# A change to a kernel

A Trainium2 kernel in Tile for eight cores. Each change is traced through the code before it is run; then its result is given, and at the end why.

## The reference

~~~python
import numpy as np
import jax
import jax.numpy as jnp
def _softmax(x, axis=-1):
    return jax.nn.softmax(x, axis=axis)
def _gelu(x):
    return jax.nn.gelu(x, approximate=True)
def _silu(x):
    return jax.nn.silu(x)
def _sigmoid(x):
    return jax.nn.sigmoid(x)
def _layernorm(x, axis=-1, eps=1e-5):
    m = jnp.mean(x, axis=axis, keepdims=True)
    v = jnp.var(x, axis=axis, keepdims=True)
    return (x - m) / jnp.sqrt(v + eps)
def _scatter_add(tgt, idx, src, axis=0):
    return tgt.at[idx].add(src)
def _segment_sum(src, seg, n):
    return jax.ops.segment_sum(src, seg, n)
kernel_name = 'mk_adj_resnorm_d1_adj_1024_4cbaf3'
def setup_float32(seed: int = 0):
    np.random.seed(seed)
    _w = jnp.asarray
    def _rec_inputs():
        import jax
        import jax.numpy as jnp
        _gk = jax.random.key(0)
        x = -0.0002928 + 1 * jax.random.normal(jax.random.fold_in(_gk, 1), (4096, 1024), jnp.float32)
        _w = (1.0 + jnp.arange(4096, dtype=jnp.float32)) ** -0.5
        _w = _w / _w.mean()
        _pij = jnp.clip(0.0078125 * _w[:, None] * _w[None, :], 0.0, 1.0)
        _a = jax.random.uniform(jax.random.fold_in(_gk, 2), (4096, 4096)) < _pij
        _af = _a.astype(jnp.float32)
        adj = _af
        return x, adj
    x, adj = _rec_inputs()
    def _L0_gnn_setup():
        import jax, jax.numpy as jnp
        import numpy as np
        N = 4096
        D_IN = 1024
        H = 16
        DH = D_IN // H
        ALPHA = 0.2
        MASK_VAL = -65500.0
        key = jax.random.key(0)
        ks = jax.random.split(key, 7)
        x = jax.random.normal(ks[0], (N, D_IN), dtype=jnp.float32)
        adj = jax.random.randint(ks[1], (N, N), 0, 2).astype(jnp.float32)
        s = 1.0 / np.sqrt(D_IN)
        W_seq = jax.random.normal(ks[2], (D_IN, D_IN), dtype=jnp.float32) * s
        a1 = jax.random.normal(ks[3], (DH,), dtype=jnp.float32) / np.sqrt(DH)
        a2 = jax.random.normal(ks[4], (DH,), dtype=jnp.float32) / np.sqrt(DH)
        W_out = jax.random.normal(ks[5], (D_IN, D_IN), dtype=jnp.float32) * s
        b_out = jax.random.normal(ks[6], (D_IN,), dtype=jnp.float32) * 0.01
        return {'x': x, 'adj': adj, 'W_seq': W_seq, 'a1': a1, 'a2': a2, 'W_out': W_out, 'b_out': b_out}
    _L0_gnn_all = _L0_gnn_setup()
    _L0_gnn_in = {k: v for k, v in _L0_gnn_all.items() if k in ('W_seq', 'a1', 'a2', 'W_out', 'b_out', )}
    del _L0_gnn_all
    return {
        "x": x,
        "adj": adj,
        "L0_gnn_W_seq": _L0_gnn_in["W_seq"],
        "L0_gnn_a1": _L0_gnn_in["a1"],
        "L0_gnn_a2": _L0_gnn_in["a2"],
        "L0_gnn_W_out": _L0_gnn_in["W_out"],
        "L0_gnn_b_out": _L0_gnn_in["b_out"],
    }
def reference_float32(x, adj, L0_gnn_W_seq, L0_gnn_a1, L0_gnn_a2, L0_gnn_W_out, L0_gnn_b_out):
    import jax
    import jax.numpy as jnp
    def _L0_gnn_ref(x, adj, W_seq, a1, a2, W_out, b_out):
        import jax, jax.numpy as jnp
        import numpy as np
        N = 4096
        D_IN = 1024
        H = 16
        DH = D_IN // H
        ALPHA = 0.2
        MASK_VAL = -65500.0
        seq = (x @ W_seq).reshape(N, H, DH)
        score1 = jnp.einsum('nhd,d->hn', seq, a1)
        score2 = jnp.einsum('nhd,d->hn', seq, a2)
        scores = score1[:, :, None] + score2[:, None, :]
        scores = jax.nn.leaky_relu(scores, negative_slope=ALPHA)
        scores = scores + (1.0 - adj)[None, :, :] * MASK_VAL
        attn = jax.nn.softmax(scores, axis=-1)
        hidden = jnp.einsum('hij,jhd->ihd', attn, seq).reshape(N, D_IN)
        hidden = hidden @ W_out + b_out
        return jax.nn.elu(hidden)
    x = _layernorm(x + _L0_gnn_ref(x, adj, L0_gnn_W_seq, L0_gnn_a1, L0_gnn_a2, L0_gnn_W_out, L0_gnn_b_out), axis=-1)
    return x
_drawn_inputs = setup_float32
def setup_float32(seed=0):
    import zlib
    import numpy as np
    out = dict(_drawn_inputs(seed))
    spreads = {}
    factors = {'L0_gnn_b_out': 6.155}
    for name, (base, spread) in spreads.items():
        noise = np.random.default_rng([zlib.crc32(name.encode()), seed]).standard_normal(out[name].shape)
        drawn = base * np.exp(spread * noise) if base else spread * noise
        out[name] = jnp.asarray(drawn.astype(out[name].dtype))
    for name, factor in factors.items():
        out[name] = (out[name] * factor).astype(out[name].dtype)
    return out
def setup_inputs():
    return {k: jnp.asarray(v).astype(jnp.bfloat16) for k, v in setup_float32(0).items()}
def reference(**inputs):
    out = reference_float32(**{k: v.astype(jnp.float32) for k, v in inputs.items()})
    return jax.tree.map(lambda v: v.astype(jnp.bfloat16), out)
~~~

## The kernel

This version passes the check below.

~~~python
from contextlib import ExitStack
from concourse import bass, mybir
from concourse import replica_groups as RG
from concourse.libnrt import PhysicalAddress, get_dma_mask_from_physical
from concourse.masks import make_identity
A = mybir.ActivationFunctionType
O = mybir.AluOpType
AX = mybir.AxisListType
BF = mybir.dt.bfloat16
F32 = mybir.dt.float32
P = 128
H = 16
DH = 64
E1 = 65
NG = 4
HG = H // NG
VW = HG * E1
GW = 4 * (VW + HG) + 2 * (VW + HG)
def input_shard_spec():
    return {"adj": (("core_a", "core_b", "hbm"), None)}
def kernel(tc, ins, outs):
    nc = tc.nc
    x, adj = ins["x"], ins["adj"]
    wseq, wout = ins["L0_gnn_W_seq"], ins["L0_gnn_W_out"]
    a1, a2, bout = ins["L0_gnn_a1"], ins["L0_gnn_a2"], ins["L0_gnn_b_out"]
    out = outs[0]
    groups = [list(range(8))]
    es = ExitStack()
    with es:
        keep = es.enter_context(tc.sbuf_pool(name="keep", bufs=1))
        ident = keep.tile([P, P], BF, name="ident")
        make_identity(nc, ident[:])
        xs = keep.tile([P, 4, 1024], BF, name="xs")
        bo = keep.tile([1, 1024], BF, name="bo")
        ones = keep.tile([1, P], BF, name="ones")
        R16 = keep.tile([P, 4, H], BF, name="R16")
        s1k = keep.tile([P, 4, H], F32, name="s1k")
        hidT = keep.tile([P, 8, 512], BF, name="hidT")
        adjD = keep.tile([P, 4, 5, 512], BF, name="adjD")
        adjX = keep.tile([P, 4, 3, 512], BF, name="adjX")
        An = keep.tile([P, 4, 4, 3, P], BF, name="An")
        Vs = [keep.tile([P, 8, GW], BF, name=f"V{g}") for g in range(NG)]
        rpool = es.enter_context(tc.sbuf_pool(name="rpool", bufs=3))
        psR = es.enter_context(tc.psum_pool(name="psR", bufs=1))
        nc.vector.memset(ones[:], 1.0)
        def vviews(g):
            full = Vs[g][:]
            V = full[:, :, 0:4 * VW].rearrange("p r (t h e) -> p r t h e", t=4, e=E1)
            o = 4 * VW
            C = full[:, :, o:o + 4 * HG].rearrange("p r (t h) -> p r t h", t=4)
            o += 4 * HG
            nC = full[:, :, o:o + 2 * HG].rearrange("p r (t h) -> p r t h", t=2)
            o += 2 * HG
            Vp = full[:, :, o:o + 2 * VW].rearrange("p r (t h e) -> p r t h e", t=2, e=E1)
            return V, C, nC, Vp
        def make_R(h):
            pr = psR.tile([P, 512], F32, name="pr")
            for t in range(4):
                nc.tensor.matmul(pr[:, t * P:(t + 1) * P], R16[:, t, h:h + 1].broadcast_to([P, P]), ident[:], start=True, stop=True)
            rb = rpool.tile([P, 512], BF, name="rb")
            nc.scalar.copy(rb[:], pr[:])
            return rb
        with (
            tc.sbuf_pool(name="pre", bufs=1) as pre,
            tc.sbuf_pool(name="prew", bufs=2) as prew,
            tc.psum_pool(name="psT", bufs=3) as psT,
            tc.psum_pool(name="psS", bufs=3) as psS,
        ):
            av = pre.tile([P, 2, DH], BF, name="av")
            xT = pre.tile([P, 8, 512], BF, name="xT")
            wv = wseq.rearrange("(k p) c -> p k c", p=P)
            pid = nc.sync.partition_id()
            Wg = []
            for g in range(NG):
                w_t = prew.tile([P, 8, 256], BF, name="w_t")
                nc.scalar.dma_start(out=w_t[:], in_=wv[:, :, g * 256:(g + 1) * 256])
                Wg.append(w_t)
                if g == 0:
                    nc.scalar.dma_start(out=av[:, 0, :], in_=a1[None, :].broadcast_to([P, DH]))
                    nc.scalar.dma_start(out=av[:, 1, :], in_=a2[None, :].broadcast_to([P, DH]))
            for t in range(4):
                nc.sync.dma_start(out=xs[:, t, :], in_=x[bass.ds(pid * 512 + t * P, P), :])
            adv = adj.rearrange("(t p) (q c) -> p t q c", p=P, q=4)
            stg = []
            for q in range(4):
                st = prew.tile([P, 4, 5, P], BF, name="stg")
                nc.sync.dma_start(out=An[:, :, q, 0:2, :].rearrange("p t j c -> p t (j c)"), in_=adv[:, :, q, 0:256])
                nc.sync.dma_start(out=st[:, :, 0:2, :].rearrange("p t j c -> p t (j c)"), in_=adv[:, :, q, 256:512])
                nc.sync.dma_start(out=An[:, :, q, 2, :], in_=adv[:, :, q, 512:640])
                nc.sync.dma_start(out=st[:, :, 2:5, :].rearrange("p t j c -> p t (j c)"), in_=adv[:, :, q, 640:1024])
                stg.append(st)
            nc.sync.dma_start(out=bo[:], in_=bout[None, :])
            for t in range(4):
                pt = psT.tile([P, 8, P], BF, name="pt")
                for k in range(8):
                    nc.tensor.transpose(pt[:, k, :], xs[:, t, k * P:(k + 1) * P], ident[:])
                if t % 2:
                    nc.scalar.copy(xT[:, :, t * P:(t + 1) * P], pt[:])
                else:
                    nc.vector.tensor_copy(xT[:, :, t * P:(t + 1) * P], pt[:])
            incs = []
            with tc.collective(replica_groups=groups, shared_outs=[v[:] for v in Vs], sems=NG) as cc:
                for g in range(NG):
                    mine = pre.tile([P, GW], BF, name=f"mine{g}")
                    Vm = mine[:, 0:4 * VW].rearrange("p (t h e) -> p t h e", t=4, e=E1)
                    o = 4 * VW
                    Cm = mine[:, o:o + 4 * HG].rearrange("p (t h) -> p t h", t=4)
                    o += 4 * HG
                    nCm = mine[:, o:o + 2 * HG].rearrange("p (t h) -> p t h", t=2)
                    o += 2 * HG
                    Vp = mine[:, o:o + 2 * VW].rearrange("p (t h e) -> p t h e", t=2, e=E1)
                    pss = []
                    for th in range(2):
                        ps = psS.tile([P, 2, HG, DH], F32, name="ps")
                        pss.append(ps)
                        for t2 in range(2):
                            t = th * 2 + t2
                            for k in range(8):
                                nc.tensor.matmul(
                                    ps[:, t2].rearrange("p h e -> p (h e)"), xT[:, k, t * P:(t + 1) * P],
                                    Wg[g][:, k, :], start=(k == 0), stop=(k == 7))
                    for w in (1, 0):
                        for th in range(2):
                            ps = pss[th]
                            tsl = slice(th * 2, th * 2 + 2)
                            psf = ps[:].rearrange("p t h e -> p (t h) e")
                            tmp = prew.tile([P, 2 * HG, DH], F32, name="tmp")
                            nc.vector.tensor_tensor(tmp[:], psf, av[:, w:w + 1, :].broadcast_to([P, 2 * HG, DH]), op=O.mult)
                            if w == 0:
                                s1v = s1k[:, tsl, g * HG:(g + 1) * HG]
                                nc.vector.tensor_reduce(out=s1v, in_=tmp[:].rearrange("p (t h) e -> p t h e", t=2), op=O.add, axis=AX.X)
                                nc.scalar.activation(R16[:, tsl, g * HG:(g + 1) * HG], s1v, A.Exp, scale=0.8)
                                continue
                            s2 = prew.tile([P, 2, HG], F32, name="s2")
                            Bf = prew.tile([P, 2, HG], F32, name="Bf")
                            nc.vector.tensor_reduce(out=s2[:].rearrange("p t h -> p (t h)"), in_=tmp[:], op=O.add, axis=AX.X)
                            nc.scalar.activation(Bf[:], s2[:], A.Exp)
                            nc.scalar.activation(Cm[:, tsl, :], s2[:], A.Exp, scale=-0.8)
                            nc.scalar.copy(Vm[:, tsl, :, DH], Bf[:])
                            for t2 in range(2):
                                nc.vector.tensor_tensor(
                                    Vm[:, th * 2 + t2, :, 0:DH], ps[:, t2],
                                    Bf[:, t2, :, None].broadcast_to([P, HG, DH]), op=O.mult)
                            if th == 0:
                                nc.gpsimd.tensor_scalar(nCm, Cm[:, 0:2, :], -1.0, None, op0=O.mult)
                                for t2 in range(2):
                                    nc.gpsimd.tensor_tensor(Vp[:, t2], Vm[:, t2], Cm[:, t2, :, None].broadcast_to([P, HG, E1]), op=O.mult)
                    incs.append(cc.remote_dma_broadcast_einops(Vs[g][:], mine[:], remote_sem=cc.sems[g], repeat="R p f -> S p R f"))
                for g in range(NG):
                    cc.wait_inc(cc.sems[g], incs[g], acquire=[Vs[g][:]])
            rbs = {}
            for q in range(4):
                for dst, src, n, eng in ((adjD[:, q, 0:2], stg[q][:, :, 0:2, :], 2, 0), (adjD[:, q, 2:4], stg[q][:, :, 2:4, :], 2, 0),
                                         (adjD[:, q, 4:5], stg[q][:, :, 4:5, :], 1, 0), (adjX[:, q, 0:2], An[:, :, q, 0:2, :], 2, 0),
                                         (adjX[:, q, 2:3], An[:, :, q, 2:3, :], 1, 0)):
                    pt = psT.tile([P, 2, 4, P], BF, name="pt")
                    for jj in range(n):
                        for t in range(4):
                            nc.tensor.transpose(pt[:, jj, t, :], src[:, t, jj, :], ident[:])
                    nc.scalar.copy(dst.rearrange("p a (t i) -> p a t i", t=4), pt[:, 0:n])
            for h in range(3):
                rbs[h] = make_R(h)
        with (
            tc.sbuf_pool(name="work", bufs=4, reuse_waits="tile") as work,
            tc.sbuf_pool(name="xw", bufs=6, reuse_waits="tile") as xw,
            tc.psum_pool(name="psA", bufs=2, reuse_waits="tile") as psA,
            tc.psum_pool(name="psX", bufs=3, reuse_waits="tile") as psX,
            tc.psum_pool(name="psH", bufs=2, reuse_waits="tile") as psH,
        ):
            for h in range(H):
                g, hh = divmod(h, HG)
                V, C, nC, Vp = vviews(g)
                rb = rbs[h] if h in rbs else make_R(h)
                dg = work.tile([P, 4, P], BF, name="dg")
                nc.vector.tensor_tensor(dg[:], rb[:].rearrange("p (t i) -> p t i", t=4), ident[:, None, :].broadcast_to([P, 4, P]), op=O.mult)
                acc = psA.tile([P, 4, E1], F32, name="acc")
                state = {"n": 0}
                total = 44 * 4
                def mm(stat, mov):
                    for ib in range(4):
                        n = state["n"]
                        state["n"] += 1
                        nc.tensor.matmul(acc[:, ib, :], stat[:, ib * P:(ib + 1) * P], mov, start=(n == 0), stop=(n == total - 1))
                late = []
                for q in range(4):
                    xt = []
                    for xi, (r, t) in enumerate(((2 * q, 0), (2 * q, 1), (2 * q + 1, 0))):
                        rm = psX.tile([P, 512], F32, name="rm")
                        for ib in range(4):
                            nc.tensor.matmul(rm[:, ib * P:(ib + 1) * P], An[:, ib, q, xi, :], dg[:, ib, :], start=True, stop=True)
                        Tx = xw.tile([P, 512], BF, name="Tx")
                        nc.scalar.activation(Tx[:], rm[:], A.Relu, bias=nC[:, r, t, hh:hh + 1])
                        xt.append((Tx, r, t, xi))
                    T = work.tile([P, 5, 512], BF, name="T")
                    dj = ((2 * q + 1, 2), (2 * q + 1, 3), (2 * q, 2), (2 * q, 3), (2 * q + 1, 1))
                    slots = (3, 4, 0, 1, 2)
                    for (r, t), s in zip(dj, slots):
                        nc.vector.tensor_scalar(T[:, s, :], rb[:], C[:, r, t, hh:hh + 1], None, op0=O.max)
                        if s == 4:
                            nc.gpsimd.tensor_tensor(T[:, 3:5], T[:, 3:5], adjD[:, q, 3:5], op=O.mult)
                    nc.vector.tensor_tensor(T[:, 0:3], T[:, 0:3], adjD[:, q, 0:3], op=O.mult)
                    for Tx, r, t, xi in xt:
                        mm(adjX[:, q, xi, :], Vp[:, r, t, hh, :])
                    for r, t, s in ((2 * q, 2, 0), (2 * q, 3, 1), (2 * q + 1, 1, 2)):
                        mm(T[:, s, :], V[:, r, t, hh, :])
                    for Tx, r, t, xi in xt:
                        mm(Tx[:], V[:, r, t, hh, :])
                    for a in late:
                        mm(*a)
                    late = [(T[:, s, :], V[:, 2 * q + 1, t, hh, :]) for t, s in ((2, 3), (3, 4))]
                for a in late:
                    mm(*a)
                rec = work.tile([P, 4], F32, name="rec")
                nc.vector.reciprocal(rec[:], acc[:, :, DH])
                if h % 2 == 0:
                    hid = work.tile([P, 4, 2, DH], BF, name="hid")
                for ib in range(4):
                    nc.scalar.activation(hid[:, ib, h % 2, :], acc[:, ib, 0:DH], A.Copy, scale=rec[:, ib:ib + 1])
                if h % 2 == 1:
                    ph = psH.tile([P, 4, P], BF, name="ph")
                    for ib in range(4):
                        nc.tensor.transpose(ph[:, ib, :], hid[:, ib].rearrange("p a e -> p (a e)"), ident[:])
                    nc.scalar.copy(hidT[:, h // 2, :], ph[:].rearrange("p t i -> p (t i)"))
        with (
            tc.sbuf_pool(name="tail", bufs=2) as tail,
            tc.psum_pool(name="psO", bufs=2) as psO,
        ):
            wo = Vs[0][:].rearrange("p r f -> p (r f)")[:, 0:8192].rearrange("p (k c) -> p k c", k=8)
            nc.sync.dma_start(out=wo, in_=wout.rearrange("(k p) c -> p k c", p=P))
            ob = adjX[:].rearrange("p q j i -> p (q j i)")[:, 0:4096].rearrange("p (t c) -> p t c", t=4)
            Gs = [Vs[g][:].rearrange("p r f -> p (r f)")[:, 0:8192].rearrange("p (r c) -> p r c", r=8) for g in (1, 2, 3)]
            Gs.append(adjD[:].rearrange("p q j i -> p (q j i)")[:, 0:8192].rearrange("p (r c) -> p r c", r=8))
            mh = tail.tile([P, 1], F32, name="mh")
            nc.gpsimd.memset(mh[:], -0.5)
            for ib in range(4):
                po = psO.tile([P, 2, 512], F32, name="po")
                for c in range(2):
                    nc.tensor.matmul(po[:, c, :], ones[:], bo[:, c * 512:(c + 1) * 512], start=True, stop=False)
                    for k in range(8):
                        nc.tensor.matmul(po[:, c, :], hidT[:, k, ib * P:(ib + 1) * P], wo[:, k, c * 512:(c + 1) * 512], start=False, stop=(k == 7))
                pof = po[:].rearrange("p a b -> p (a b)")
                ex = tail.tile([P, 1024], BF, name="ex")
                z = tail.tile([P, 1024], F32, name="z")
                st = tail.tile([P, 2, 6], F32, name="st")
                mv_ = tail.tile([P, 2], F32, name="mv_")
                sd = tail.tile([P, 1], F32, name="sd")
                rs = tail.tile([P, 1], F32, name="rs")
                nm = tail.tile([P, 1], F32, name="nm")
                nc.scalar.activation(ex[:], pof, A.Exp)
                nc.vector.scalar_tensor_tensor(z[:], pof, 0.0, xs[:, ib, :], op0=O.max, op1=O.add)
                nc.vector.scalar_tensor_tensor(z[:], ex[:], 1.0, z[:], op0=O.min, op1=O.add)
                for c in range(2):
                    nc.vector.bn_stats(out=st[:, c, :], in_=z[:, c * 512:(c + 1) * 512])
                nc.vector.bn_aggr(out=mv_[:], in_=st[:])
                nc.vector.tensor_scalar(sd[:], mv_[:, 1:2], 1e-5, None, op0=O.add)
                nc.gpsimd.tensor_tensor(rs[:], sd[:], mh[:], op=O.pow)
                nc.vector.scalar_tensor_tensor(nm[:], mv_[:, 0:1], -1.0, rs[:], op0=O.mult, op1=O.mult)
                nc.scalar.activation(ob[:, ib, :], z[:], A.Identity, scale=rs[:], bias=nm[:])
            ov = out.rearrange("(r t p) c -> p r t c", p=P, t=4)
            with tc.collective(replica_groups=groups, shared_outs=Gs, sems=4) as cc:
                for arm in tc.SwitchCoreId([mybir.EngineType.Pool], n=128):
                    rank = arm.logical % 8
                    base = arm.logical - rank
                    tgt = RG.logical_to_physical_core_id(base, arm.node_id_4)
                    pa = PhysicalAddress.from_phys(tgt, node_id=arm.node_id_4)
                    if rank == 0:
                        cc.wait_entry_barrier(synchronizes=Gs)
                        tot = 0
                        for r in range(1, 8):
                            src = RG.logical_to_physical_core_id(base + r, arm.node_id_4)
                            tot += get_dma_mask_from_physical(src, tgt).bit_count()
                        for ib in range(4):
                            cc.wait_inc(cc.sems[ib], tot, acquire=[Gs[ib]])
                    else:
                        mask = get_dma_mask_from_physical(arm.pa.phys, tgt)
                        for ib in range(4):
                            cc.remote_dma(Gs[ib][:, rank, :], ob[:, ib, :], remote_sem=cc.sems[ib], pid=pa.pnc, routing_id=pa.rid, dma_engine_mask=mask)
            n = 0
            for ib in range(4):
                for r in range(8):
                    src = ob[:, ib, :] if r == 0 else Gs[ib][:, r, :]
                    (nc.sync if n % 2 == 0 else nc.scalar).dma_start(out=ov[:, r, ib, :], in_=src)
                    n += 1
~~~

## The check

Each version is built for the chip and then run in the instruction-level simulator with its race detector on. The run must end, and the outputs must be finite and agree with the reference within bounds. A version can fail by a data race, a semaphore race, a deadlock, NaN or inf, wrong values, a read of memory that it has not written, or a refusal by the build. The simulator fills memory that was never written with NaN and refuses most reads of bytes that still belong to an earlier tile. Tile gives a tile its slot at its first write; tiles of one tag take their slots in the order in which the code first writes them, while other ready work may be reordered; a deadlock over slots is found when the kernel is built.

## Change 1, to the kernel above

~~~diff
--- before.py
+++ after.py
@@ -35,6 +35,7 @@
         ones = keep.tile([1, P], BF, name="ones")
         R16 = keep.tile([P, 4, H], BF, name="R16")
         s1k = keep.tile([P, 4, H], F32, name="s1k")
+        Wa = keep.tile([P, 8, 32], BF, name="Wa")
         hidT = keep.tile([P, 8, 512], BF, name="hidT")
         adjD = keep.tile([P, 4, 5, 512], BF, name="adjD")
         adjX = keep.tile([P, 4, 3, 512], BF, name="adjX")
@@ -62,104 +63,119 @@
             return rb
         with (
             tc.sbuf_pool(name="pre", bufs=1) as pre,
-            tc.sbuf_pool(name="prew", bufs=2) as prew,
+            tc.sbuf_pool(name="prem", bufs=1) as prem,
             tc.psum_pool(name="psT", bufs=3) as psT,
             tc.psum_pool(name="psS", bufs=3) as psS,
+            tc.psum_pool(name="psW", bufs=1) as psW,
         ):
-            av = pre.tile([P, 2, DH], BF, name="av")
-            xT = pre.tile([P, 8, 512], BF, name="xT")
+            stg = [pre.tile([P, 4, 5, P], BF, name=f"stg{q}") for q in range(2)]
+            W = pre.tile([P, NG, 8, 256], BF, name="W")
+            abd = pre.tile([P, 2, 2], BF, name="abd")
+            Bf = pre.tile([P, 4, H], F32, name="Bf")
+            xT = hidT
+            WT = adjD[:].rearrange("p q j i -> p (q j i)")[:, 0:8192].rearrange("p (c k) -> p c k", c=8)
             wv = wseq.rearrange("(k p) c -> p k c", p=P)
             pid = nc.sync.partition_id()
-            Wg = []
             for g in range(NG):
-                w_t = prew.tile([P, 8, 256], BF, name="w_t")
-                nc.scalar.dma_start(out=w_t[:], in_=wv[:, :, g * 256:(g + 1) * 256])
-                Wg.append(w_t)
-                if g == 0:
-                    nc.scalar.dma_start(out=av[:, 0, :], in_=a1[None, :].broadcast_to([P, DH]))
-                    nc.scalar.dma_start(out=av[:, 1, :], in_=a2[None, :].broadcast_to([P, DH]))
+                nc.scalar.dma_start(out=W[:, g], in_=wv[:, :, g * 256:(g + 1) * 256])
+            nc.vector.memset(abd[:], 0.0)
+            for w, aw in ((0, a1), (1, a2)):
+                for hh in range(2):
+                    nc.gpsimd.dma_start(out=abd[hh * DH:(hh + 1) * DH, hh, w:w + 1], in_=aw[:, None])
             for t in range(4):
                 nc.sync.dma_start(out=xs[:, t, :], in_=x[bass.ds(pid * 512 + t * P, P), :])
             adv = adj.rearrange("(t p) (q c) -> p t q c", p=P, q=4)
-            stg = []
             for q in range(4):
-                st = prew.tile([P, 4, 5, P], BF, name="stg")
+                st = stg[q % 2]
                 nc.sync.dma_start(out=An[:, :, q, 0:2, :].rearrange("p t j c -> p t (j c)"), in_=adv[:, :, q, 0:256])
                 nc.sync.dma_start(out=st[:, :, 0:2, :].rearrange("p t j c -> p t (j c)"), in_=adv[:, :, q, 256:512])
                 nc.sync.dma_start(out=An[:, :, q, 2, :], in_=adv[:, :, q, 512:640])
                 nc.sync.dma_start(out=st[:, :, 2:5, :].rearrange("p t j c -> p t (j c)"), in_=adv[:, :, q, 640:1024])
-                stg.append(st)
-            nc.sync.dma_start(out=bo[:], in_=bout[None, :])
+                if q == 1:
+                    nc.sync.dma_start(out=bo[:], in_=bout[None, :])
+            flip = [0]
+            def pcopy(dst, src):
+                flip[0] ^= 1
+                if flip[0]:
+                    nc.scalar.copy(dst, src)
+                else:
+                    nc.vector.tensor_copy(dst, src)
+            psw = psW.tile([P, 8, 8, 4], F32, name="psw")
+            for g in range(NG):
+                for c2 in range(2):
+                    pt = psT.tile([P, 8, P], BF, name="pt")
+                    for k in range(8):
+                        nc.tensor.transpose(pt[:, k, :], W[:, g, k, c2 * P:(c2 + 1) * P], ident[:])
+                    c = g * 2 + c2
+                    pcopy(WT[:, c, :].rearrange("p (k j) -> p k j", k=8), pt[:])
+                    for k in range(8):
+                        nc.tensor.matmul(psw[:, k, c, :], WT[:, c, k * P:(k + 1) * P], abd[:].rearrange("p a b -> p (a b)"), start=True, stop=True)
+            nc.vector.tensor_copy(Wa[:], psw[:].rearrange("p k c j -> p k (c j)"))
             for t in range(4):
                 pt = psT.tile([P, 8, P], BF, name="pt")
                 for k in range(8):
                     nc.tensor.transpose(pt[:, k, :], xs[:, t, k * P:(k + 1) * P], ident[:])
-                if t % 2:
-                    nc.scalar.copy(xT[:, :, t * P:(t + 1) * P], pt[:])
-                else:
-                    nc.vector.tensor_copy(xT[:, :, t * P:(t + 1) * P], pt[:])
+                pcopy(xT[:, :, t * P:(t + 1) * P], pt[:])
+            pssc = psS.tile([P, 4, H, 2], F32, name="ps")
+            for t in range(4):
+                for k in range(8):
+                    nc.tensor.matmul(pssc[:, t].rearrange("p h w -> p (h w)"), xT[:, k, t * P:(t + 1) * P], Wa[:, k, :], start=(k == 0), stop=(k == 7))
+            s1v = pssc[:, :, :, 0]
+            s2v = pssc[:, :, :, 1]
+            nc.scalar.activation(Bf[:], s2v, A.Exp)
+            mines = []
+            for g in range(NG):
+                mine = prem.tile([P, GW], BF, name=f"mine{g}")
+                Vm = mine[:, 0:4 * VW].rearrange("p (t h e) -> p t h e", t=4, e=E1)
+                o = 4 * VW
+                Cm = mine[:, o:o + 4 * HG].rearrange("p (t h) -> p t h", t=4)
+                o += 4 * HG
+                nCm = mine[:, o:o + 2 * HG].rearrange("p (t h) -> p t h", t=2)
+                o += 2 * HG
+                Vp = mine[:, o:o + 2 * VW].rearrange("p (t h e) -> p t h e", t=2, e=E1)
+                hs = slice(g * HG, (g + 1) * HG)
+                nc.scalar.activation(Cm, s2v[:, :, hs], A.Exp, scale=-0.8)
+                nc.scalar.copy(Vm[:, :, :, DH], Bf[:, :, hs])
+                nc.gpsimd.tensor_scalar(nCm, Cm[:, 0:2, :], -1.0, None, op0=O.mult)
+                mines.append((mine, Vm, Cm, Vp, hs))
+            nc.scalar.activation(R16[:], s1v, A.Exp, scale=0.8)
+            nc.scalar.copy(s1k[:], s1v)
+            def adjT(q):
+                st = stg[q % 2]
+                for dst, src, n in ((adjD[:, q, 0:2], st[:, :, 0:2, :], 2), (adjD[:, q, 2:4], st[:, :, 2:4, :], 2),
+                                    (adjD[:, q, 4:5], st[:, :, 4:5, :], 1), (adjX[:, q, 0:2], An[:, :, q, 0:2, :], 2),
+                                    (adjX[:, q, 2:3], An[:, :, q, 2:3, :], 1)):
+                    pt = psT.tile([P, 2, 4, P], BF, name="pt")
+                    for jj in range(n):
+                        for t in range(4):
+                            nc.tensor.transpose(pt[:, jj, t, :], src[:, t, jj, :], ident[:])
+                    pcopy(dst.rearrange("p a (t i) -> p a t i", t=4), pt[:, 0:n])
+            rbs = {}
             incs = []
             with tc.collective(replica_groups=groups, shared_outs=[v[:] for v in Vs], sems=NG) as cc:
                 for g in range(NG):
-                    mine = pre.tile([P, GW], BF, name=f"mine{g}")
-                    Vm = mine[:, 0:4 * VW].rearrange("p (t h e) -> p t h e", t=4, e=E1)
-                    o = 4 * VW
-                    Cm = mine[:, o:o + 4 * HG].rearrange("p (t h) -> p t h", t=4)
-                    o += 4 * HG
-                    nCm = mine[:, o:o + 2 * HG].rearrange("p (t h) -> p t h", t=2)
-                    o += 2 * HG
-                    Vp = mine[:, o:o + 2 * VW].rearrange("p (t h e) -> p t h e", t=2, e=E1)
-                    pss = []
+                    mine, Vm, Cm, Vp, hs = mines[g]
                     for th in range(2):
                         ps = psS.tile([P, 2, HG, DH], F32, name="ps")
-                        pss.append(ps)
                         for t2 in range(2):
                             t = th * 2 + t2
                             for k in range(8):
                                 nc.tensor.matmul(
                                     ps[:, t2].rearrange("p h e -> p (h e)"), xT[:, k, t * P:(t + 1) * P],
-                                    Wg[g][:, k, :], start=(k == 0), stop=(k == 7))
-                    for w in (1, 0):
-                        for th in range(2):
-                            ps = pss[th]
-                            tsl = slice(th * 2, th * 2 + 2)
-                            psf = ps[:].rearrange("p t h e -> p (t h) e")
-                            tmp = prew.tile([P, 2 * HG, DH], F32, name="tmp")
-                            nc.vector.tensor_tensor(tmp[:], psf, av[:, w:w + 1, :].broadcast_to([P, 2 * HG, DH]), op=O.mult)
-                            if w == 0:
-                                s1v = s1k[:, tsl, g * HG:(g + 1) * HG]
-                                nc.vector.tensor_reduce(out=s1v, in_=tmp[:].rearrange("p (t h) e -> p t h e", t=2), op=O.add, axis=AX.X)
-                                nc.scalar.activation(R16[:, tsl, g * HG:(g + 1) * HG], s1v, A.Exp, scale=0.8)
-                                continue
-                            s2 = prew.tile([P, 2, HG], F32, name="s2")
-                            Bf = prew.tile([P, 2, HG], F32, name="Bf")
-                            nc.vector.tensor_reduce(out=s2[:].rearrange("p t h -> p (t h)"), in_=tmp[:], op=O.add, axis=AX.X)
-                            nc.scalar.activation(Bf[:], s2[:], A.Exp)
-                            nc.scalar.activation(Cm[:, tsl, :], s2[:], A.Exp, scale=-0.8)
-                            nc.scalar.copy(Vm[:, tsl, :, DH], Bf[:])
+                                    W[:, g, k, :], start=(k == 0), stop=(k == 7))
+                        tsl = slice(th * 2, th * 2 + 2)
+                        nc.vector.tensor_tensor(
+                            Vm[:, tsl, :, 0:DH], ps[:], Bf[:, tsl, hs, None].broadcast_to([P, 2, HG, DH]), op=O.mult)
+                        if th == 0:
                             for t2 in range(2):
-                                nc.vector.tensor_tensor(
-                                    Vm[:, th * 2 + t2, :, 0:DH], ps[:, t2],
-                                    Bf[:, t2, :, None].broadcast_to([P, HG, DH]), op=O.mult)
-                            if th == 0:
-                                nc.gpsimd.tensor_scalar(nCm, Cm[:, 0:2, :], -1.0, None, op0=O.mult)
-                                for t2 in range(2):
-                                    nc.gpsimd.tensor_tensor(Vp[:, t2], Vm[:, t2], Cm[:, t2, :, None].broadcast_to([P, HG, E1]), op=O.mult)
+                                nc.gpsimd.tensor_tensor(Vp[:, t2], Vm[:, t2], Cm[:, t2, :, None].broadcast_to([P, HG, E1]), op=O.mult)
                     incs.append(cc.remote_dma_broadcast_einops(Vs[g][:], mine[:], remote_sem=cc.sems[g], repeat="R p f -> S p R f"))
+                    adjT(g)
+                    if g == 0:
+                        rbs[0] = make_R(0)
+                        rbs[1] = make_R(1)
                 for g in range(NG):
                     cc.wait_inc(cc.sems[g], incs[g], acquire=[Vs[g][:]])
-            rbs = {}
-            for q in range(4):
-                for dst, src, n, eng in ((adjD[:, q, 0:2], stg[q][:, :, 0:2, :], 2, 0), (adjD[:, q, 2:4], stg[q][:, :, 2:4, :], 2, 0),
-                                         (adjD[:, q, 4:5], stg[q][:, :, 4:5, :], 1, 0), (adjX[:, q, 0:2], An[:, :, q, 0:2, :], 2, 0),
-                                         (adjX[:, q, 2:3], An[:, :, q, 2:3, :], 1, 0)):
-                    pt = psT.tile([P, 2, 4, P], BF, name="pt")
-                    for jj in range(n):
-                        for t in range(4):
-                            nc.tensor.transpose(pt[:, jj, t, :], src[:, t, jj, :], ident[:])
-                    nc.scalar.copy(dst.rearrange("p a (t i) -> p a t i", t=4), pt[:, 0:n])
-            for h in range(3):
-                rbs[h] = make_R(h)
         with (
             tc.sbuf_pool(name="work", bufs=4, reuse_waits="tile") as work,
             tc.sbuf_pool(name="xw", bufs=6, reuse_waits="tile") as xw,
~~~

### Trace

1. The diff, in order.
   - `keep` gains `Wa` [P,8,32] BF.
   - Pool `prew` goes, `prem` (bufs=1) arrives, and PSUM pool `psW` (1 bank) arrives.
   - `stg` becomes two fixed tiles, `stg0` and `stg1`. `W`, `abd` and `Bf` are new, `xT` is now `hidT`, and `WT` is a view of `adjD`.
   - The weights go into `W[:, g]`. `abd` is cleared, then filled by four GpSimd DMAs.
   - The adjacency loads use `st = stg[q % 2]`, and `bo` is loaded at q == 1.
   - `pcopy` alternates ScalarE and VectorE. `psw` holds W times the vectors a1, a2, and `Wa` is its copy.
   - Scores come from `pssc` (tag `ps`). `Bf`, `Cm`, `nCm`, `R16` and `s1k` derive from it.
   - `adjT(q)` replaces the transpose loop and is called as `adjT(g)` inside the collective. `make_R(0)` and `make_R(1)` follow at g == 0.

2. PSUM banks in the first phase: `psR` 1, `psT` 3, `psS` 3 and `psW` 1, which is 8. `psw` is 8*8*4*4 = 1024 bytes, `pssc` is 4*16*2*4 = 512 bytes, and a `ps` tile is 2*4*64*4 = 2048 bytes. Each fits one bank, and eight banks exist. The later phase keeps 1+2+3+2 = 8.

3. SBUF bytes per partition.
   - `keep`: 256+8192+2048+256+128+256+512+8192+20480+12288+12288, plus 4*25344 = 101376, gives 166272.
   - `rpool`: 3072, running sum 169344.
   - `pre`: stg 10240, W 16384, abd padded to 32, Bf 256, together 26912.
   - `prem`: 4*3168 = 12672.
   - The total is 208928. The Trainium skill's SBUF page gives 224 KiB less 16 KiB of scratch, so about 208 KiB. About 3,900 bytes remain. The old phase held 212608, so pressure falls.

4. Is the score algebra right? Block c of 128 columns holds heads 2c and 2c+1. After the transpose, `WT[:, c, k*P:(k+1)*P]` has partition = column within c and free = row within k. `abd` at partitions 0..63 holds a1, a2 in [0, w], and partitions 64..127 hold them in [1, w], with zeros elsewhere from `nc.vector.memset(abd[:], 0.0)`. The matmul gives [row, (hh w)] for k and c, and `k (c j)` in `Wa` is index c*4+hh*2+w, so head*2+w. `pssc[:, t]` as (h w) matches for c = 0, 3 and 7. Every element of `abd` and `Wa` is written before it is read.

5. Do the accumulation flags interfere? Each `psw` matmul is a complete group with start and stop, and a later start clears bits but no data, by the Trainium skill's PSUM page. In `pssc` the groups for t = 0..3 run one after another, each finishing k = 7 before the next start. Nothing is overwritten, and the readers come after all four.

6. Are the aliases ordered? `WT` covers elements 0..8191 of the 10240 in `adjD`. `adjT(0)` writes `adjD[:, 0]` later through the same tile, on bytes that the `psw` matmuls for c = 0..2 read, so a tracked dependency holds the copy back. `xT` is `hidT`, whose first write as `hidT` comes at h = 1, after the g = 3 matmuls in program order. Both close by tile access history.

7. Operand legality. The merged multiply has `Vm[:, tsl, :, 0:DH]` and `ps[:]` as [P,2,4,64], with `Bf[:, tsl, hs, None]` broadcast to that shape. It has one PSUM input, an SBUF output and three free dims. In the changed code GpSimd computes only on `Cm`, `nCm`, `Vm` and `Vp`, all SBUF. The `abd` DMAs put 64 single elements on 64 partitions, which is slow but no dtype changes. `mine` is fully written: `V` columns 0..63 by the multiply, column 64 by the copy, then `C`, `nC` and `Vp`.

8. `make_R(0)` and `make_R(1)` read `R16`, written by `nc.scalar.activation(R16[:], s1v, A.Exp, scale=0.8)` before the collective. Only two `rb` tiles are made early, and h = 2 calls `make_R` itself because `h in rbs` fails. Three `rpool` slots suffice.

9. Who owns the bytes of `stg` when `adjT` reads them? The old code created a new tile for each q, so the q = 2 load had to wait for the slot of the q = 0 tile until its transposes were done. The new code creates two tiles once. The load loop runs to its end first:
   - q = 0 writes `stg[0]` with columns 256..511 and 640..1023.
   - q = 1 writes `stg[1]` with columns 1280..1535 and 1664..2047.
   - q = 2 writes `stg[0]` again, with 2304..2559 and 2688..3071.
   - q = 3 writes `stg[1]` again, with 3328..3583 and 3712..4095.

   `adjT(0)` is traced only after all of these. Does any line read `stg[0]` between the q = 0 and q = 2 loads? None does, as the only reader is `st = stg[q % 2]` inside `adjT`, called from the collective loop.

10. What does the dependency tracker make of that? Trace order is write, write, read on one tile. The second write is ordered after the first, and the transposes of `adjT(0)` after the second. There is no race and no unwritten byte, but `adjD[:, 0]` receives q = 2's mask and `adjD[:, 1]` receives q = 3's. `adjT(2)` and `adjT(3)` then read the same contents, which are right for them. `An`, indexed by q, stays right, so `adjX` is right.

11. How large is the effect? In the main loop `adjD[:, q, ...]` masks five of the eight source blocks of each q against `V` of ranks 2q and 2q+1. For q = 0 and 1, ten of 32 blocks use another block's mask. Edge density falls as index^-0.5, so the affected columns carry about (6.6+6.7+3.4+4.5)/64, a third, of a row's neighbours. These are replaced by unrelated, sparser ones. A typical row has some tens of neighbours, so its hidden values have size near 0.2 and shift by a comparable amount. The residual and layernorm keep outputs near 1, leaving errors around 0.1 over most elements, far above bf16 rounding. Denominators stay positive: the sparsest rows keep about 14 expected neighbours, so NaN is improbable.

12. Weighing. Space, banks, flags, aliases and score algebra close. The reuse of `stg[q % 2]` gives wrong masks on every schedule, silently and with finite numbers. The lesser doubts are the builder's view of the one-element-wide `abd` DMAs and the width of the tolerance. The forecast is finite but wrong outputs.

Verdict before the run: it gives wrong values (chance of passing: 5 in 100).

### Result

The version gave wrong values.

~~~text
AssertionError: relative error 1.855526e-01 > 2e-2
assert 0.1855526314096197 < 0.02
~~~

## Trying a fix

Steps 9 to 11 found this fault. The relative error of 1.855526e-01 against the bound 2e-2 fits wrong masks in `adjD[:, 0]` and `adjD[:, 1]`. Here each q gets its own logical tile; four fixed ones would exceed the roughly 3,900 bytes left, so two rotating slots serve.

~~~diff
--- before.py
+++ after.py
@@ -65,9 +65,10 @@
             tc.sbuf_pool(name="pre", bufs=1) as pre,
             tc.sbuf_pool(name="prem", bufs=1) as prem,
+            tc.sbuf_pool(name="prew", bufs=2) as prew,
             tc.psum_pool(name="psT", bufs=3) as psT,
             tc.psum_pool(name="psS", bufs=3) as psS,
             tc.psum_pool(name="psW", bufs=1) as psW,
         ):
-            stg = [pre.tile([P, 4, 5, P], BF, name=f"stg{q}") for q in range(2)]
+            stg = []
             W = pre.tile([P, NG, 8, 256], BF, name="W")
             abd = pre.tile([P, 2, 2], BF, name="abd")
@@ -87,5 +88,6 @@
             adv = adj.rearrange("(t p) (q c) -> p t q c", p=P, q=4)
             for q in range(4):
-                st = stg[q % 2]
+                st = prew.tile([P, 4, 5, P], BF, name="stg")
+                stg.append(st)
                 nc.sync.dma_start(out=An[:, :, q, 0:2, :].rearrange("p t j c -> p t (j c)"), in_=adv[:, :, q, 0:256])
                 nc.sync.dma_start(out=st[:, :, 0:2, :].rearrange("p t j c -> p t (j c)"), in_=adv[:, :, q, 256:512])
@@ -142,5 +144,5 @@
             nc.scalar.copy(s1k[:], s1v)
             def adjT(q):
-                st = stg[q % 2]
+                st = stg[q]
                 for dst, src, n in ((adjD[:, q, 0:2], st[:, :, 0:2, :], 2), (adjD[:, q, 2:4], st[:, :, 2:4, :], 2),
                                     (adjD[:, q, 4:5], st[:, :, 4:5, :], 1), (adjX[:, q, 0:2], An[:, :, q, 0:2, :], 2),
~~~

With one tile per q, the q = 2 load waits for `adjT(0)` to release its slot, and q = 3 for `adjT(1)`. The total stays 208928 bytes. Those transposes need no later load, so no cycle appears, although the loads now wait on work inside the collective, as the old `w_t` loads did. The remaining risk is a second numerical fault that the large error hid, such as the bf16 rounding in `Wa`. Chance of passing: 88 in 100.

The patched version passed the check.

The run confirms that one staging tile per q, over two rotating slots, brings the outputs within 2e-2, and that no larger numerical fault stood behind the first. The build also found no deadlock with the loads waiting on transposes traced inside the collective. The patch cures the fault and keeps the rest of the change and its 208928 bytes. Its three hunks were tested only together, and the patched version was not run on a chip.

## Why change 1 failed

The deciding rule comes from the code's own order: on one tile, a second write replaces the first for every later reader, and tracked dependencies keep that order. Before the change, each q made a new `st` under a tag with `bufs=2`. The third tile was a separate object that waited for its slot until the first one's transposes were done. A chip would run the same ordered program and give the same wrong masks.

The trace in hindsight. The forecast was right. Steps 9 and 10 decided it and hold: they found no reader of `stg[0]` between the q = 0 and q = 2 loads. Step 3's figure for the old phase, 212608, stands on recount: the old `prew` held, per buffer, `w_t` 4096, `stg` 5120, `tmp` 2048 and two small tiles of 32, so 11328, twice 22656; old `pre` was `av` 256, `xT` 8192 and four `mine` of 3168, so 21120; with old `keep` 165760 and `rpool` 3072 that is 212608. Step 11's error near 0.1 was an estimate; the run gave 0.1856. The result settles step 12's doubt about the tolerance. The failing run reached the comparison, so the build took the `abd` DMAs. The patched version passed with the score algebra unchanged, which bears out step 4.

To carry over. When a tile made afresh in each loop trip becomes a fixed buffer indexed by `q % 2`, check that the reader of trip q stands in the code before the write of trip q + 2; the slot wait that a fresh tile brought is gone.
